# A change to a kernel

A Trainium2 kernel in raw Bass. Each change is traced through the code before it is run; then its result is given, and at the end why.

## The inputs

From the reference program:

~~~python
kernel_name = 'mk_prb_d1_jaxref_r8_70d9e1'
~~~

The reference program's inputs, by name, type and shape:

~~~text
L0_attn_hidden_states: float32 [1, 2048, 256]
L0_attn_Wq: float32 [256, 256]
L0_attn_bq: float32 [256]
L0_attn_Wk: float32 [256, 256]
L0_attn_bk: float32 [256]
L0_attn_Wv: float32 [256, 256]
L0_attn_bv: float32 [256]
L0_attn_Wo: float32 [256, 256]
L0_attn_bo: float32 [256]
L0_ffn_router_w: float32 [8, 256]
L0_ffn_gate_w: float32 [8, 176, 256]
L0_ffn_up_w: float32 [8, 176, 256]
L0_ffn_down_w: float32 [8, 256, 176]
~~~

## The kernel

This version passes the check below. Parts that the changes do not touch are left out, as marked.

~~~python
from contextlib import ExitStack
import concourse.bass as bass
from concourse import mybir
ALU = mybir.AluOpType
ACT = mybir.ActivationFunctionType
AX = mybir.AxisListType
F32 = mybir.dt.float32
BF16 = mybir.dt.bfloat16
I32 = mybir.dt.int32
U32 = mybir.dt.uint32
P = 128
S, HID, HEADS = 2048, 256, 16
DH = HID // HEADS
NT = S // P
HC = HID // P
START = -(-S // 10)
RECENT = S // 4
NK = START + RECENT
E, I = 8, 176
IH = I // 2
EPS = 1e-5
SCALE = DH ** -0.5
NSLOT = NT + E - 1
QB = 512
NQB = S // QB
CHUNKS = [(0, P, 0), (P, START - P, 1)] + [
    (START + P * j, P, (S - RECENT) // P + j) for j in range(RECENT // P)]
NCH = len(CHUNKS)
KR = 6 * DH
KM = KR + 2
UNITS = NCH * NQB
RING = 3
VW = 32
LOADS = 12 * 16
ORDER = 2 * ("SMSSMSMP" + "SMSSMSMP" + "SMSSMSP")
assert (ORDER.count("S"), ORDER.count("M"), ORDER.count("P")) == (UNITS, NT, NCH)
ROUNDS = (HEADS - 4) // RING
XR = 4
XB = 6
XROUNDS = (NSLOT - 1 - XB) // XR
XE = XB + XR * XROUNDS
assert XE - XB == NT
EARLY_MAX = 6 * 512
FIRST_AT = {0: EARLY_MAX, 1: 0, 2: 1024, 3: EARLY_MAX}
C_ID, C_TRI, C_ONE, C_CNT = 0, P, 2 * P, 3 * P
C_REV = C_CNT + NT
C_SLOT = C_REV + E
C_END = C_SLOT + NSLOT
def layer(nc, x_d, wqk_d, wv_d, wo_d, bqk_d, bvo_d, rt_d, gu_d, dn_d, tab_d, const_d,
          q_dram, k_dram, o_dram, sum_dram, recip_dram, xs_dram, y_dram, out_d):
    with ExitStack() as ctx:
        def sb(name, shape, dt=F32):
            return ctx.enter_context(nc.sbuf_tensor(name, shape, dt))
        def sem(name):
            return ctx.enter_context(nc.semaphore(name))
# ... lines 56 to 76 left out
        v_op = [sb(f"v_op{n}", [P, NCH * VW]) for n in range(RING)]
        o_st = [sb(f"o_st{n}", [P, QB]) for n in range(RING)]
        sum_c = sb("sum_c", [P, RING, NT])
        recip_c = sb("recip_c", [P, RING, NT])
        parts = sb("parts", [P, 2, 3, 2, QB], BF16)
        zeros = sb("zeros", [P, HID])
        stats = sb("stats", [P, NT, 6])
        mv = sb("mv", [P, NT, 2])
        var = sb("var", [P, NT])
        std = sb("std", [P, NT])
        rstd = sb("rstd", [P, NT])
        mx = sb("mx", [P, RING, NT])
        neg = sb("neg", [P, RING, 2 * NT], BF16)
        neg_row = sb("neg_row", [2 * NT, RING, P], BF16)
        id16 = sb("id16", [P, P], BF16)
        te = {n: sb("te_" + n, [P, NT, E]) for n in
              ("logit", "best", "rev", "hot", "gone", "rest", "offs", "rank", "row", "mine")}
        tk = {n: sb("tk_" + n, [P, NT]) for n in
              ("top", "pick", "second", "gap", "ratio", "denom", "weight", "row")}
        scan = [o_st[1 + n // 2][:, QB // 2 * (n % 2):QB // 2 * (n % 2) + QB // 2].rearrange(
            "p (e t) -> p e t", e=E) for n in range(4)] + [sb("scan4", [P, E, 2 * NT])]
        more = sb("more", [P, E, NT])
        tiles = [sb(f"tiles{n}", [P, 2 * E]) for n in range(4)]
        first_row = sb("first_row", [P, E])
        past = sb("past", [P, NSLOT, E - 1])
        expert_f = sb("expert_f", [P, NSLOT])
        expert = sb("expert", [P, NSLOT], I32)
        row_of = sb("row_of", [P, NT], U32)
        ys = [sb(f"ys{n}", [P, HID]) for n in range(XR)]
        temps = probs[:, :, :].rearrange("p r n -> p (r n)")
        xsT, th, ga, hid, hidT = [], [], [], [], []
        at = 0
        for n in range(2):
            for group, rows, size in ((xsT, P, HC * P), (th, P, I), (ga, P, I), (hid, P, I)):
                group.append(temps[0:rows, at:at + size])
                at += size
            hidT.append((temps[:, at:at + 2 * P] if n == 0 else zeros)[0:IH, :])
            at += 2 * P if n == 0 else 0
        logits_T = o_st[0]
        xs = [o_st[n // 2][:, HID * (n % 2):HID * (n % 2) + HID] for n in range(XR)]
        last_recip = o_st[1]
        prob = [probs[:, 0, :], dn[:, 0:S], probs[:, 1, :], probs[:, 2, :],
                wqk[:].rearrange("p w n -> p (w n)"), gu[:, 0:S]]
        ps = ctx.enter_context(nc.psum_tensor("ps", [P, 8 * 512], F32))
        def bank(n):
            return ps[:, 512 * n:512 * n + 512]
        turned_neg = ps[0:2 * NT, 2048 - P // 2:2048].bitcast(BF16)
        early_turned_neg = ps[0:2 * NT, 4096 - P // 2:4096].bitcast(BF16)
        ident, tri, ones = (const[:, c:c + P] for c in (C_ID, C_TRI, C_ONE))
        x_in = [sem(f"x_in{g}") for g in range(4)]
        const_in, wqk_in, tab_in = sem("const_in"), sem("wqk_in"), sem("tab_in")
        wv_in, rt_in, expert_w_in, wo_in = (sem(n) for n in ("wv_in", "rt_in", "expert_w_in", "wo_in"))
        dve_step = sem("dve_step")
        var_ready, std_ready, xn_ready = sem("var_ready"), sem("std_ready"), sem("xn_ready")
        xT_in_psum, xnT_ready = sem("xT_in_psum"), sem("xnT_ready")
        logits_ready, logits_read = sem("logits_ready"), sem("logits_read")
        logits_T_ready, logits_T_copied = sem("logits_T_ready"), sem("logits_T_copied")
        hot_ready, rank_ready, rank_read = sem("hot_ready"), sem("rank_ready"), sem("rank_read")
        gap_ready, ratio_ready, route_ready = sem("gap_ready"), sem("ratio_ready"), sem("route_ready")
        proj_ready, proj_read = sem("proj_ready"), sem("proj_read")
        turned_ready, hi_ready, rest_ready, mid_ready, lo_ready = (
            sem(n) for n in ("turned_ready", "hi_ready", "rest_ready", "mid_ready", "lo_ready"))
        lo_on_pool = sem("lo_on_pool")
        parts_stored = [sem(f"parts_stored{n}") for n in range(2)]
        v_in_psum, v_read = sem("v_in_psum"), sem("v_read")
        zero_ready, ones_ready, id16_ready = sem("zero_ready"), sem("ones_ready"), sem("id16_ready")
        zero_filled, scattered, residual_ready = (
            sem(n) for n in ("zero_filled", "scattered", "residual_ready"))
        xs_first = sem("xs_first")
        xs_in = [sem(f"xs_in{n}") for n in range(XR)]
        ys_stored = [sem(f"ys_stored{n}") for n in range(XR)]
        xs_turned, xsT_ready, gu_done, tanh_done, half_done, hid_done = (
            sem(n) for n in ("xs_turned", "xsT_ready", "gu_done", "tanh_done", "half_done", "hid_done"))
        hid_turned, hidT_ready, down_done, ys_ready = (
            sem(n) for n in ("hid_turned", "hidT_ready", "down_done", "ys_ready"))
        gathered = sem("gathered")
        qk_loaded, v_loaded = sem("qk_loaded"), sem("v_loaded")
        last_q_loaded = sem("last_q_loaded")
        max_scored, max_reduced = sem("max_scored"), sem("max_reduced")
        neg_hi, neg_ready, neg_turned, neg_copied, neg_loaded = (
            sem(n) for n in ("neg_hi", "neg_ready", "neg_turned", "neg_copied", "neg_loaded"))
        scored, exp_done, pv_done, o_copied, o_stored = (
            sem(n) for n in ("scored", "exp_done", "pv_done", "o_copied", "o_stored"))
        attn_in = [sem(f"attn_in{n}") for n in range(3)]
        last_in = [sem(f"last_in{b}") for b in range(NQB)]
        last_inverted = sem("last_inverted")
        sum_stored, sum_in, recip_done, recip_stored = (
            sem(n) for n in ("sum_stored", "sum_in", "recip_done", "recip_stored"))
        attn_ready, out_proj, y_added, out_ready, out_stored = (
            sem(n) for n in ("attn_ready", "out_proj", "y_added", "out_ready", "out_stored"))
        PROJ = [(0, 0, START, 0), (0, S - RECENT, RECENT, START)] + [
            (1, QB * b, QB, QB * b) for b in range(NQB)]
        NPROJ = len(PROJ)
        LAST = NPROJ - 1
        PBANKS = [(0, 1), (2, 3), (5, 6), (0, 1), (2, 3), (6, 7)]
        VBANKS = (4, 7, 4, 7, 4, 5)
        LOW_ON_POOL = (3, 4, 5)
        V_AFTER = {1: (0, 1), 3: (2, 3), 4: (4, 5)}
        V_READ_AT = {2: (0, 1), 3: (2, 3), 4: (4, 5)}
        RANK_AT = 1
        def wait_lowest(engine, u):
            if u in LOW_ON_POOL:
                engine.wait_ge(lo_on_pool, LOW_ON_POOL.index(u) + 1)
            else:
                engine.wait_ge(lo_ready, u + 1 - len([n for n in LOW_ON_POOL if n < u]))
        def form_lowest(engine, u):
            n, r = PROJ[u][2], u % RING
            engine.wait_ge(mid_ready, u + 1)
            engine.tensor_tensor(parts[:, u % 2, 2, :, 0:n], rot[:, r, 1:4:2, 0:n], parts[:, u % 2, 1, :, 0:n],
                                 ALU.subtract).then_inc(lo_on_pool if u in LOW_ON_POOL else lo_ready, 1)
        block = ctx.enter_context(nc.Block())
        @block.sync
        def _(sp):
            xv = x_d.rearrange("(t p) d -> p t d", p=P)
            for g in range(4):
                sp.dma_start(x_sb[:, 4 * g:4 * g + 4, :], xv[:, 4 * g:4 * g + 4, :]).then_inc(x_in[g], 16)
                if g == 0:
                    sp.dma_start(const[:], const_d).then_inc(const_in, 16)
                    sp.dma_start(rt[:], rt_d).then_inc(rt_in, 16)
            sp.wait_ge(x_in[3], 16)
            sp.dma_start(wqk[:, 0:2, :].rearrange("p w n -> p (w n)"), wqk_d).then_inc(wqk_in, 16)
            sp.dma_start(bqk[:], bqk_d).then_inc(wqk_in, 16)
            sp.dma_start(tab[:].rearrange("p a n -> p (a n)"), tab_d).then_inc(tab_in, 16)
            sp.dma_start(wv[:], wv_d).then_inc(wv_in, 16)
            sp.dma_start(bvo[:], bvo_d.broadcast_to([P, 2 * HID])).then_inc(wv_in, 16)
            def store_part(u, part):
                is_q, t0, n, c0 = PROJ[u]
                if part < 2:
                    sp.wait_ge((hi_ready, mid_ready)[part], u + 1)
                else:
                    wait_lowest(sp, u)
                dst = (q_dram if is_q else k_dram)[part, :, c0:c0 + n].rearrange("(p two) n -> p two n", two=2)
                sp.dma_start(dst, parts[:, u % 2, part, :, 0:n]).then_inc(parts_stored[u % 2], 16)
            sp.wait_ge(ones_ready, 1)
            sp.dma_start(gu[:], gu_d).then_inc(expert_w_in, 16)
            sp.dma_start(dn[:], dn_d).then_inc(expert_w_in, 16)
            sp.dma_start(wo[:], wo_d).then_inc(wo_in, 16)
            for u in range(LAST):
                for part in range(3):
                    store_part(u, part)
            def load_q(h, slot, term, c0, c1, done):
                part = (0, 0, 0, 1, 1, 2)[term]
                sp.dma_start(q_op[slot][DH * term:DH * term + DH, c0:c1],
                             q_dram[part, bass.ds(h * DH, DH), c0:c1]).then_inc(done, 16)
            def load_term(h, slot, term, queries=S):
                load_q(h, slot, term, 0, queries, qk_loaded)
                part = (0, 1, 2, 0, 1, 0)[term]
                sp.dma_start(k_op[slot][DH * term:DH * term + DH, :],
                             k_dram[part, bass.ds(h * DH, DH), :]).then_inc(qk_loaded, 16)
            def load_head(h, slot, queries=S):
                for term in range(6):
                    load_term(h, slot, term, queries)
            def load_xs(t, slot):
                sp.dma_start(xs[slot], xs_dram[bass.ds(t * P, P), :]).then_inc(xs_in[slot], 16)
            def store_ys(t, slot):
                sp.wait_ge(ys_ready, t + 1)
                sp.dma_start(y_dram[bass.ds(t * P, P), :], ys[slot][:]).then_inc(ys_stored[slot], 16)
            def expert_step(t, slot, load=True, store=True):
                if load:
                    sp.wait_ge(xs_turned, t + 1)
                    load_xs(t + XR, slot)
                if store:
                    store_ys(t - 2, (slot - 2) % XR)
            for t in range(3 * XR):
                expert_step(t, t % XR, store=t >= 2)
                if t == 1:
                    for n in range(2):
                        sp.wait_ge(parts_stored[n], 48 * len(range(n, LAST, 2)))
                    load_head(0, 0, S - QB)
                if t == 5:
                    store_part(LAST, 0)
                    store_part(LAST, 1)
                if t == 6:
                    store_part(LAST, 2)
                if t == 8:
                    sp.wait_ge(parts_stored[LAST % 2], 48 * len(range(LAST % 2, NPROJ, 2)))
                    for term in range(6):
                        load_q(0, 0, term, S - QB, S, last_q_loaded)
                if t >= 9:
                    for term in (2 * (t - 9), 2 * (t - 9) + 1):
                        load_term(1, 1, term)
            with sp.Fori(3, (NSLOT - XR) // XR) as i:
                for j in range(XR):
                    expert_step(i * XR + j, j)
            tail = range((NSLOT - XR) // XR * XR, NSLOT + 2)
            for t in tail[:-2]:
                expert_step(t, t % XR, load=t + XR < NSLOT)
            def load_neg(h, slot):
                sp.wait_ge(neg_copied, h + 1)
                sp.dma_start(q_op[slot][KR:KM, :].rearrange("s (t p) -> s t p", p=P),
                             neg_row[:, slot, :]).then_inc(neg_loaded, 16)
            def store_o(h, slot):
                sp.wait_ge(o_copied, h + 1)
                sp.dma_start(sum_dram[bass.ds(h, 1), :].rearrange("a (b n) -> (a b) n", b=NQB),
                             o_st[slot][DH:P:VW, :]).then_inc(sum_stored, 16)
                for b in range(NQB):
                    sp.dma_start(o_dram[bass.ds(h * DH, DH), QB * b:QB * b + QB],
                                 o_st[slot][VW * b:VW * b + DH, :]).then_inc(o_stored, 16)
                sp.wait_ge(sum_stored, (h + 1) * 16)
                sp.dma_start(sum_c[:, slot, :], sum_dram[bass.ds(h, 1), :].rearrange("a (p f) -> (a p) f", p=P)
                             ).then_inc(sum_in, 16)
            def store_recip(h, slot):
                sp.wait_ge(recip_done, h + 1)
                sp.dma_start(recip_dram[bass.ds(h, 1), :].rearrange("a (p f) -> (a p) f", p=P),
                             recip_c[:, slot, :]).then_inc(recip_stored, 16)
            def head_step(h, k, first=False, load=True, turn=True):
                if load:
                    if not first:
                        sp.wait_ge(scored, h * UNITS)
                    load_head(h + 2, (k + 2) % RING)
                if not first:
                    store_o(h - 1, (k - 1) % RING)
                if turn:
                    load_neg(h + 1, (k + 1) % RING)
                if not first:
                    store_recip(h - 1, (k - 1) % RING)
            def load_attn(h0, h1, done):
                m, p0, p1 = h0 * DH // P, h0 * DH % P, (h1 - 1) * DH % P + DH
                sp.wait_ge(o_stored, 16 * NQB * h1)
                sp.dma_start(attnT[p0:p1, m, :], o_dram[h0 * DH:h1 * DH, :]).then_inc(done, 16)
                sp.wait_ge(recip_stored, 16 * h1)
                for h in range(h0, h1):
                    sp.dma_start(recips[h * DH % P:h * DH % P + DH, m, :],
                                 recip_dram[h:h + 1, :].broadcast_to([DH, S])).then_inc(done, 16)
            load_neg(0, 0)
            for t in tail[-2:]:
                expert_step(t, t % XR, load=False)
            head_step(0, 0, first=True)
            head_step(1, 1)
            with sp.Fori(0, ROUNDS) as i:
                for j in range(RING):
                    head_step(i * RING + 2 + j, (2 + j) % RING)
            load_attn(0, HEADS // 2, attn_in[0])
            head_step(14, 2, load=False)
            load_attn(HEADS // 2, HEADS - 2, attn_in[1])
            head_step(15, 0, load=False, turn=False)
            load_attn(HEADS - 2, HEADS - 1, attn_in[2])
            sp.wait_ge(o_copied, HEADS)
            for b in range(NQB):
                sp.dma_start(attnT[P - DH:P, HC - 1, QB * b:QB * b + QB],
                             o_st[0][VW * b:VW * b + DH, :]).then_inc(last_in[b], 16)
            sp.wait_ge(last_inverted, 1)
            for b in range(NQB):
                sp.dma_start(recips[P - DH:P, HC - 1, QB * b:QB * b + QB],
                             last_recip[VW * b + DH:VW * b + 2 * DH, :]).then_inc(last_in[b], 16)
            ov = out_d.rearrange("(t p) d -> p t d", p=P)
            for pair in range(NT // 2):
                sp.wait_ge(out_ready, pair + 1)
                sp.dma_start(ov[:, 2 * pair:2 * pair + 2, :], x_sb[:, 2 * pair:2 * pair + 2, :]
                             ).then_inc(out_stored, 16)
            sp.wait_ge(out_stored, 16 * (NT // 2))
        @block.gpsimd
        def _(pool):
# ... lines 330 to 350 left out
            def copy_v(h, slot):
                pool.tensor_copy(v_op[slot][:], v_all[:, bass.ds(h * (NCH * VW), NCH * VW)]
                                 ).then_inc(v_loaded, 1)
# ... lines 354 to 357 left out
            for n in range(XR):
                pool.wait_ge(ys_stored[n], 16 * len(range(n, NSLOT, XR)))
            for t in range(NT):
                pool.indirect_dma_start(
# ... lines 362 to 367 left out
            ins.then_inc(residual_ready, 1)
            with pool.Fori(1, 5) as i:
                for k in range(RING):
                    pool.wait_ge(pv_done, (i * RING + (k - 2)) * NCH)
# ... lines 372 to 375 left out
        def _(pe):
# ... lines 377 to 388 left out
            for b in range(NQB):
                pe.wait_ge(xnT_ready, 2 * b + 2)
                for m in range(HC):
                    ins = pe.matmul(bank(4)[VW * b:VW * b + VW, :], rt[:, VW * m:VW * m + VW],
                                    xnT[:, m, QB * b:QB * b + QB], start=m == 0, stop=m == HC - 1)
            ins.then_inc(logits_T_ready, 1)
            pe.wait_ge(logits_T_copied, 1)
            for j in range(QB // P):
                ins = pe.transpose(bank(7)[:, P * j:P * j + P], logits_T[:, P * j:P * j + P], ident)
            ins.then_inc(logits_ready, 1)
            def project_v(c):
                c0, rows, tile = CHUNKS[c]
                if c == 0:
                    pe.wait_ge(wv_in, 32)
# ... lines 403 to 412 left out
            pe.wait_ge(wqk_in, 32)
            for u, (is_q, t0, n, c0) in enumerate(PROJ):
                if u == RANK_AT:
                    pe.wait_ge(hot_ready, 1)
                    hot = te["hot"][:].rearrange("p t e -> p (t e)")
                    pe.matmul(bank(7)[:, 0:NT * E], tri, hot, start=True, stop=True)
                    pe.matmul(bank(7)[:, NT * E:2 * NT * E], ones, hot, start=True,
                              stop=True).then_inc(rank_ready, 1)
                if RING <= u < LAST:
                    pe.wait_ge(proj_read, 4 * (u - RING + 1))
                if u == LAST:
                    pe.wait_ge(v_read, 4)
                for odd in range(2):
                    for m in range(HC):
                        ins = pe.matmul(bank(PBANKS[u][odd])[:, 0:n],
                                        wqk[:, is_q, HID * m + P * odd:HID * m + P * odd + P],
                                        xnT[:, m, t0:t0 + n], start=m == 0, stop=m == HC - 1)
                ins.then_inc(proj_ready, 1)
                for c in V_AFTER.get(u, ()):
                    project_v(c)
            def turn_rows(t, slot, rnd):
                if isinstance(t, int) and t < XR:
                    pe.wait_ge(xs_first, 16 * XR)
                else:
                    pe.wait_ge(xs_in[slot], rnd * 16)
                if not isinstance(t, int) or t > 0:
                    pe.wait_ge(xsT_ready, t)
                for m in range(HC):
                    ins = pe.transpose(bank(2)[:, P * m:P * m + P], xs[slot][:, P * m:P * m + P], ident)
                ins.then_inc(xs_turned, 1)
            def gate_up(t, b, free=True):
                e = pe.value_load(expert[0:1, bass.ds(t, 1)], min_val=0, max_val=E - 1)
                pe.wait_ge(xsT_ready, t + 1)
                if free:
                    pe.wait_ge(hid_done, t - 1)
                for m in range(HC):
                    ins = pe.matmul(bank(b)[:, 0:2 * I], xsT[b][:, P * m:P * m + P],
                                    gu[:, bass.ds(e * (HC * 2 * I) + 2 * I * m, 2 * I)],
                                    start=m == 0, stop=m == HC - 1)
                ins.then_inc(gu_done, 1)
            def down(t, b, free=True):
                e = pe.value_load(expert[0:1, bass.ds(t, 1)], min_val=0, max_val=E - 1)
                pe.wait_ge(hidT_ready, t + 1)
                if free:
                    pe.wait_ge(ys_ready, t - 1)
                for m in range(2):
                    ins = pe.matmul(bank(4 + b)[:, 0:HID], hidT[b][:, P * m:P * m + P],
                                    dn[:, bass.ds(e * (2 * HID) + HID * m, HID)],
                                    start=m == 0, stop=m == 1)
                ins.then_inc(down_done, 1)
            def turn_hidden(t, b):
                pe.wait_ge(hid_done, t + 1)
                if not isinstance(t, int) or t > 0:
                    pe.wait_ge(hidT_ready, t)
                for m in range(2):
                    ins = pe.transpose(bank(3)[0:IH, P * m:P * m + P], hid[b][:, IH * m:IH * m + IH], ident)
                ins.then_inc(hid_turned, 1)
            def early_max_tile(t):
                pe.wait_ge(max_reduced, t)
                for c0, n in ((0, 512), (512, NK - 512)):
                    ins = pe.matmul(ps[:, EARLY_MAX + c0:EARLY_MAX + c0 + n], q_op[0][0:KR, bass.ds(t * P, P)],
                                    k_op[0][0:KR, c0:c0 + n], start=True, stop=True)
                ins.then_inc(max_scored, 1)
            def max_tile(h, t, slot, at=None):
                pe.wait_ge(max_reduced, h * NT + t - 1)
                if at is None:
                    at = 1024 * (t % 2)
                    if t == 3:
                        pe.wait_ge(neg_copied, h)
                    if t == 1:
                        turn_neg(h - 1, (slot - 1) % RING)
                for c0, n in ((0, 512), (512, NK - 512)):
                    ins = pe.matmul(ps[:, at + c0:at + c0 + n], q_op[slot][0:KR, P * t:P * t + P],
                                    k_op[slot][0:KR, c0:c0 + n], start=True, stop=True)
                ins.then_inc(max_scored, 1)
            def turn_neg(h, slot, into=turned_neg):
                pe.wait_ge(neg_ready, h + 1)
                pe.transpose(into, neg[:, slot, :], id16[:]).then_inc(neg_turned, 1)
            def expert_step(s, j, rnd):
                static = isinstance(s, int)
                if not static or s < NSLOT:
                    gate_up(s, j % 2, not static or s >= 2)
                if not static or XB <= s < XE:
                    early_max_tile(s - XB)
                elif s == XE:
                    turn_neg(0, 0, early_turned_neg)
                if not static or s + 1 < NSLOT:
                    turn_rows(s + 1, (j + 1) % XR, rnd)
                if not static or s >= 2:
                    down(s - 2, j % 2, not static or s >= 4)
                if static and s == XE + 1:
                    pe.wait_ge(qk_loaded, 2 * LOADS)
                    pe.wait_ge(neg_copied, 1)
                    max_tile(1, 0, 1, FIRST_AT[0])
                if not static or 1 <= s <= NSLOT:
                    turn_hidden(s - 1, (j + 1) % 2)
                if static and s == XE + 1:
                    max_tile(1, 1, 1, FIRST_AT[1])
                if static and s == XE + 2:
                    max_tile(1, 2, 1, FIRST_AT[2])
            pe.wait_ge(proj_read, 4 * LAST)
            pe.wait_ge(v_read, NCH)
            pe.wait_ge(expert_w_in, 32)
            turn_rows(0, 0, 0)
            for s in range(XB):
                expert_step(s, s % XR, (s + 1) // XR)
            pe.wait_ge(qk_loaded, LOADS)
            pe.wait_ge(proj_read, 4 * NPROJ)
            with pe.Fori(0, XROUNDS - 1) as i:
                for j in range(XB, XB + XR):
                    expert_step(i * XR + j, j % XR, i + (j + 1) // XR)
            pe.wait_ge(last_q_loaded, 6 * 16)
            for s in range(XE - XR, XE):
                expert_step(s, s % XR, (s + 1) // XR)
            for s in range(XE, NSLOT + 2):
                expert_step(s, s % XR, (s + 1) // XR)
            def pv(h, c, slot, head0=False):
                rows = CHUNKS[c][1]
                pe.wait_ge(exp_done, h * UNITS + NQB * (c + 1))
                if c == 0:
                    pe.wait_ge(v_loaded, h + 1)
                    if not head0:
                        pe.wait_ge(o_copied, h)
                for b in range(NQB):
                    ins = pe.matmul(bank(7)[VW * b:VW * b + VW, :], v_op[slot][0:rows, VW * c:VW * c + VW],
                                    prob[c][0:rows, QB * b:QB * b + QB],
                                    start=c == 0, stop=c == NCH - 1)
                ins.then_inc(pv_done, 1)
            def head_step(h, k, first=False, rest_of_next=True, start_after=True):
                u = j = p = 0
                for what in ORDER:
                    if what == "S":
                        c, b = divmod(u, NQB)
                        c0, rows, _ = CHUNKS[c]
                        if not (first and u < RING):
                            pe.wait_ge(exp_done, h * UNITS + u - (RING - 1))
                        if u == 0:
                            pe.wait_ge(neg_loaded, (h + 1) * 16)
                        pe.matmul(bank(4 + u % RING)[0:rows, :], k_op[k][:, c0:c0 + rows],
                                  q_op[k][:, QB * b:QB * b + QB], start=True, stop=True).then_inc(scored, 1)
                        u += 1
                    elif what == "M":
                        if j < NT // 2 and rest_of_next:
                            max_tile(h + 1, NT // 2 + j, (k + 1) % RING)
                        if j >= NT // 2 and start_after:
                            if j == NT // 2:
                                pe.wait_ge(qk_loaded, (h + 3) * LOADS)
                            max_tile(h + 2, j - NT // 2, (k + 2) % RING)
                        if j == NT // 2 + 1 and rest_of_next and not start_after:
                            pe.wait_ge(max_reduced, (h + 2) * NT)
                            turn_neg(h + 1, (k + 1) % RING)
                        j += 1
                    else:
                        if p > 0:
                            pv(h, p - 1, k, first)
                        elif not first:
                            pv(h - 1, NCH - 1, (k - 1) % RING)
                        p += 1
            pe.wait_ge(ones_ready, RING + 1)
            pe.wait_ge(hidT_ready, NSLOT)
            pe.wait_ge(ys_ready, NSLOT)
            for t in range(3, NT // 2):
                max_tile(1, t, 1, FIRST_AT.get(t, 1024 * (t % 2)))
            head_step(0, 0, first=True)
            head_step(1, 1)
            with pe.Fori(0, ROUNDS) as i:
                for j in range(RING):
                    head_step(i * RING + 2 + j, (2 + j) % RING)
            head_step(14, 2, start_after=False)
            head_step(15, 0, rest_of_next=False, start_after=False)
            pv(15, NCH - 1, 0)
            def out_tile(t, m):
                pe.wait_ge(attn_ready, NQB * m + t // 4 + 1)
                ins = pe.matmul(ps[:, HID * t:HID * t + HID], attnT[:, m, P * t:P * t + P],
                                wo[:, HID * m:HID * m + HID], start=m == 0 and t % 2 == 0,
                                stop=m == HC - 1, skip_group_check=True)
                if m == HC - 1 and t % 2 == 1:
                    ins.then_inc(out_proj, 1)
            pe.wait_ge(wo_in, 16)
            pe.wait_ge(neg_copied, HEADS)
            for m in range(HC):
                for t in range(NT):
                    if m == 0 and t == NT // 2:
# ... lines 596 to 599 left out
        def _(dve):
            steps = [0]
            def step(ins):
                steps[0] += 1
                ins.then_inc(dve_step, 1)
            def settle():
                dve.wait_ge(dve_step, steps[0])
            def moments(g):
                dve.wait_ge(x_in[g], 16)
                for t in range(4 * g, 4 * g + 4):
                    step(dve.bn_stats(stats[:, t, :], x_sb[:, t, :]))
                settle()
                for t in range(4 * g, 4 * g + 4):
                    step(dve.bn_aggr(mv[:, t, :], stats[:, t, :]))
                settle()
                dve.tensor_scalar(var[:, 4 * g:4 * g + 4], mv[:, 4 * g:4 * g + 4, 1], EPS, None,
                                  ALU.add).then_inc(var_ready, 1)
            def normalize(g):
                dve.wait_ge(std_ready, g + 1)
                step(dve.reciprocal(rstd[:, 4 * g:4 * g + 4], std[:, 4 * g:4 * g + 4]))
                settle()
                for t in range(4 * g, 4 * g + 4):
                    ins = dve.tensor_scalar(xn[:, t, :], x_sb[:, t, :], mv[:, t, 0:1], rstd[:, t:t + 1],
                                            ALU.subtract, ALU.mult)
                ins.then_inc(xn_ready, 1)
# ... lines 625 to 633 left out
            def over_tokens(ap):
                return ap.rearrange("p (a e) -> p a e", a=1).broadcast_to([P, NT, E])
            def over_experts(ap):
                return ap.rearrange("p (t a) -> p t a", a=1).broadcast_to([P, NT, E])
# ... lines 638 to 708 left out
            def products(u, first=0, end=4):
                is_q, t0, n, c0 = PROJ[u]
                r = u % RING
                dve.wait_ge(proj_ready, u + 1)
                if u >= RING:
                    wait_lowest(dve, u - RING)
                for into, odd, fn in ((0, 0, 0), (1, 1, 1), (2, 0, 1), (3, 1, 0))[first:end]:
                    col = HC * is_q + odd
                    ins = dve.scalar_tensor_tensor(rot[:, r, into, 0:n], bank(PBANKS[u][odd])[:, 0:n],
                                                   bqk[:, col:col + 1], tab[:, fn, t0:t0 + n],
                                                   ALU.add, ALU.mult)
                    ins.then_inc(proj_read, 1)
            def turn(u):
                n, r = PROJ[u][2], u % RING
                dve.wait_ge(proj_read, 4 * (u + 1))
                dve.tensor_tensor(rot[:, r, 0, 0:n], rot[:, r, 0, 0:n], rot[:, r, 1, 0:n], ALU.subtract
                                  ).then_inc(turned_ready, 1)
                dve.tensor_tensor(rot[:, r, 2, 0:n], rot[:, r, 2, 0:n], rot[:, r, 3, 0:n], ALU.add
                                  ).then_inc(turned_ready, 1)
            def rest(u):
                n, r = PROJ[u][2], u % RING
                dve.wait_ge(turned_ready, 2 * (u + 1))
                dve.wait_ge(hi_ready, u + 1)
                dve.tensor_tensor(rot[:, r, 1:4:2, 0:n], rot[:, r, 0:4:2, 0:n], parts[:, u % 2, 0, :, 0:n],
                                  ALU.subtract).then_inc(rest_ready, 1)
            v_view = v_all[:].rearrange("p (h c w) -> p h c w", h=HEADS, c=NCH)
            def add_bv(c):
                rows = CHUNKS[c][1]
                dve.wait_ge(v_in_psum, c + 1)
                dve.tensor_tensor(v_view[0:rows, :, c, 0:DH],
                                  bank(VBANKS[c])[0:rows, 0:HID].rearrange("p (h d) -> p h d", h=HEADS),
                                  bvo[0:rows, 0:HID].rearrange("p (h d) -> p h d", h=HEADS),
                                  ALU.add).then_inc(v_read, 1)
# ... lines 742 to 744 left out
            dve.wait_ge(wv_in, 32)
            for u in range(LAST + 1):
                if u == RANK_AT - 1:
                    route()
                if u < LAST:
                    products(u)
                if u > 0:
                    rest(u - 1)
                if u < LAST:
                    turn(u)
                if u > 0 and u - 1 not in LOW_ON_POOL:
# ... lines 756 to 758 left out
            def early_reduce_tile(t):
                dve.wait_ge(max_scored, t + 1)
                dve.tensor_reduce(mx[:, 0, bass.ds(t, 1)], ps[:, EARLY_MAX:EARLY_MAX + NK], AX.X, ALU.max
                                  ).then_inc(max_reduced, 1)
            def reduce_tile(h, t, slot, at=None):
                dve.wait_ge(max_scored, h * NT + t + 1)
                if at is None:
                    at = 1024 * (t % 2)
                dve.tensor_reduce(mx[:, slot, t:t + 1], ps[:, at:at + NK], AX.X, ALU.max
                                  ).then_inc(max_reduced, 1)
            def negate(h, slot):
                dve.wait_ge(max_reduced, (h + 1) * NT)
                dve.tensor_scalar(neg[:, slot, 0:NT], mx[:, slot, :], -1.0, None, ALU.mult
                                  ).then_inc(neg_hi, 1)
                dve.wait_ge(neg_hi, h + 1)
                dve.scalar_tensor_tensor(neg[:, slot, NT:2 * NT], mx[:, slot, :], -1.0,
                                         neg[:, slot, 0:NT], ALU.mult, ALU.subtract
                                         ).then_inc(neg_ready, 1)
            def copy_neg(h, slot, early=False, early0=False):
                dve.wait_ge(neg_turned, h + 1)
                if not early:
                    dve.wait_ge(neg_loaded, (h - 2) * 16)
                dve.tensor_copy(neg_row[:, slot, :], early_turned_neg if early0 else turned_neg
                                ).then_inc(neg_copied, 1)
            def expert_step(s, b):
                static = isinstance(s, int)
                if not static:
                    early_reduce_tile(s - XB)
                if not static or s < NSLOT:
                    dve.wait_ge(tanh_done, s + 1)
                    if not static or s >= 2:
                        dve.wait_ge(hid_done, s - 1)
                    dve.scalar_tensor_tensor(ga[b], th[b], 1.0, bank(b)[:, 0:I], ALU.add, ALU.mult
                                             ).then_inc(half_done, 1)
                    dve.wait_ge(half_done, s + 1)
                    if not static or s >= 2:
                        dve.wait_ge(hid_turned, s - 1)
                    dve.scalar_tensor_tensor(hid[b], ga[b], 0.5, bank(b)[:, I:2 * I], ALU.mult, ALU.mult
                                             ).then_inc(hid_done, 1)
                if not static or 1 <= s <= NSLOT:
                    dve.wait_ge(hid_turned, s)
                    if not static or s >= 3:
                        dve.wait_ge(down_done, s - 2)
                    dve.tensor_copy(hidT[1 - b], bank(3)[0:IH, 0:2 * P]).then_inc(hidT_ready, 1)
            for s in range(XB):
                expert_step(s, s % 2)
                if s < 2:
                    products(LAST, 2 * s, 2 * s + 2)
                elif s == 2:
                    turn(LAST)
                elif s == 3:
                    rest(LAST)
            with dve.Fori(0, XROUNDS) as i:
                for j in range(XB, XB + XR):
                    expert_step(i * XR + j, j % 2)
            negate(0, 0)
            for s in range(XE, NSLOT + 1):
                expert_step(s, s % 2)
                if s == XE:
                    copy_neg(0, 0, early=True, early0=True)
            def invert(h, slot):
                dve.wait_ge(sum_in, (h + 1) * 16)
                if not (isinstance(h, int) and h == 0):
                    dve.wait_ge(recip_stored, h * 16)
                dve.reciprocal(recip_c[:, slot, :], sum_c[:, slot, :]).then_inc(recip_done, 1)
            def head_step(h, k, rest_of_next=True, start_after=True, early=False):
                if rest_of_next:
                    for t in range(NT // 2, NT):
# ... lines 827 to 841 left out
            head_step(1, 1, early=True)
            with dve.Fori(0, ROUNDS) as i:
                for j in range(RING):
                    head_step(i * RING + 2 + j, (2 + j) % RING)
            head_step(14, 2, start_after=False)
            def divide(m, p0, p1, b, done=None):
                rows = slice(p0, p1)
                cols = slice(QB * b, QB * b + QB)
                ins = dve.tensor_tensor(attnT[rows, m, cols], attnT[rows, m, cols], recips[rows, m, cols],
                                        ALU.mult)
                if done is not None:
                    ins.then_inc(done, 1)
            dve.wait_ge(attn_in[0], 16 * (1 + HEADS // 2))
            for b in range(NQB):
# ... lines 856 to 878 left out
        def _(act):
            def root(g):
                act.wait_ge(var_ready, g + 1)
                act.activation(std[:, 4 * g:4 * g + 4], var[:, 4 * g:4 * g + 4], ACT.Sqrt
                               ).then_inc(std_ready, 1)
            def copy_xT(pair):
                act.wait_ge(xT_in_psum, pair + 1)
                act.copy(xnT[:, :, 2 * P * pair:2 * P * pair + 2 * P],
                         bank(pair % 4).rearrange("p (m n) -> p m n", m=HC)).then_inc(xnT_ready, 1)
# ... lines 888 to 898 left out
            def highest(u):
                n, r = PROJ[u][2], u % RING
                act.wait_ge(turned_ready, 2 * (u + 1))
                if u >= 2:
                    act.wait_ge(parts_stored[u % 2], 48 * (u // 2))
                act.copy(parts[:, u % 2, 0, :, 0:n], rot[:, r, 0:4:2, 0:n]).then_inc(hi_ready, 1)
            def middle(u):
                n, r = PROJ[u][2], u % RING
                act.wait_ge(rest_ready, u + 1)
                act.copy(parts[:, u % 2, 1, :, 0:n], rot[:, r, 1:4:2, 0:n]).then_inc(mid_ready, 1)
            for u in range(LAST - 1):
                highest(u)
                middle(u)
            highest(LAST - 1)
            def copy_rows(t, b, static_first=False):
                act.wait_ge(xs_turned, t + 1)
                if not static_first:
                    act.wait_ge(gu_done, t - 1)
                act.copy(xsT[b], bank(2)[:, 0:HC * P]).then_inc(xsT_ready, 1)
            def expert_step(s, j, rnd):
                static = isinstance(s, int)
                b = j % 2
                if not static or s < NSLOT:
                    act.wait_ge(gu_done, s + 1)
                    if not static or s >= 2:
                        act.wait_ge(half_done, s - 1)
                    act.activation(th[b], bank(b)[:, 0:I], ACT.Tanh, scale=0.5).then_inc(tanh_done, 1)
                if not static or s + 1 < NSLOT:
                    copy_rows(s + 1, 1 - b, static and s + 1 < 2)
                if not static or s >= 2:
                    slot = (j - 2) % XR
                    act.wait_ge(down_done, s - 1)
                    if not static or rnd > 0:
                        act.wait_ge(ys_stored[slot], rnd * 16)
                    act.copy(ys[slot][:], bank(4 + b)[:, 0:HID]).then_inc(ys_ready, 1)
            copy_rows(0, 0, True)
            middle(LAST - 1)
            wait_lowest(act, 3)
            for s in range(XB):
                expert_step(s, s % XR, (s - 2) // XR)
                if s == 3:
                    highest(LAST)
                if s == 4:
                    middle(LAST)
            with act.Fori(0, XROUNDS) as i:
                for j in range(XB, XB + XR):
                    expert_step(i * XR + j, j % XR, i + (j - 2) // XR)
            for s in range(XE, NSLOT + 2):
                expert_step(s, s % XR, (s - 2) // XR)
            def copy_o(h, slot):
                act.wait_ge(pv_done, (h + 1) * NCH)
                if not (isinstance(h, int) and h == 0):
                    act.wait_ge(o_stored, h * (16 * NQB))
                act.copy(o_st[slot][:], bank(7)).then_inc(o_copied, 1)
            def head_step(h, k, first=False):
                for u in range(UNITS):
                    c, b = divmod(u, NQB)
                    rows = CHUNKS[c][1]
                    if b == 0 and not first:
                        act.wait_ge(pv_done, h * NCH + (c + 1 - NCH))
                    act.wait_ge(scored, h * UNITS + u + 1)
                    act.activation(prob[c][0:rows, QB * b:QB * b + QB], bank(4 + u % RING)[0:rows, :],
                                   ACT.Exp, scale=SCALE).then_inc(exp_done, 1)
                    if u == NQB and not first:
                        copy_o(h - 1, (k - 1) % RING)
            head_step(0, 0, first=True)
            head_step(1, 1)
            with act.Fori(0, ROUNDS) as i:
                for j in range(RING):
                    head_step(i * RING + 2 + j, (2 + j) % RING)
# ... lines 969 to 971 left out
def _tables():
    import numpy as np
    f = np.float32
    theta = f(1.0) / np.power(f(10000.0), np.arange(0, DH, 2, dtype=f) / f(DH))
    angle = np.arange(S, dtype=f)[:, None] * theta[None, :]
    sin, cos = np.sin(angle).T, np.cos(angle).T
    tab = np.stack([np.tile(cos, (P // (DH // 2), 1)), np.tile(sin, (P // (DH // 2), 1))], axis=1)
# ... lines 979 to 986 left out
def kernel(L0_attn_hidden_states, L0_attn_Wq, L0_attn_bq, L0_attn_Wk, L0_attn_bk, L0_attn_Wv, L0_attn_bv,
           L0_attn_Wo, L0_attn_bo, L0_ffn_router_w, L0_ffn_gate_w, L0_ffn_up_w, L0_ffn_down_w):
    import numpy as np
    import concourse.bacc as bacc
    from concourse.bass_utils import run_bass_kernel_spmd
    split = np.arange(HID).reshape(-1, 2).T.reshape(-1)
    def turned(w):
        w = np.asarray(w)
        return w.T.reshape(HC, P, -1).transpose(1, 0, 2).reshape(P, -1)
    def column(b):
        return np.asarray(b).reshape(HC, P).T
# ... lines 998 to 1015 left out
    arrays = {n + "_in": np.ascontiguousarray(a) for n, a in arrays.items()}
    nc = bacc.Bacc("TRN2", target_bir_lowering=False, num_devices=1)
    ins = [nc.dram_tensor(n, a.shape, F32, kind="ExternalInput").ap() for n, a in arrays.items()]
    scratch = [nc.dram_tensor(n, shape, dt, kind="Internal").ap() for n, shape, dt in (
# ... lines 1020 to 1023 left out
    out = nc.dram_tensor("out", (S, HID), F32, kind="ExternalOutput").ap()
# ... lines 1025 to 1028 left out
~~~

## The check

Each version is built for the chip and then run in the instruction-level simulator with its race detector on. The run must end, and the outputs must be finite and agree with the reference within bounds. A version can fail by a data race, a semaphore race, a deadlock, NaN or inf, wrong values, a read of memory that it has not written, or a refusal by the build. The simulator fills memory that was never written with NaN and refuses most reads of bytes that still belong to an earlier tile.

## Change 1, to the kernel above

~~~diff
--- before.py
+++ after.py
@@ -239,7 +239,7 @@
                     store_ys(t - 2, (slot - 2) % XR)
             for t in range(3 * XR):
                 expert_step(t, t % XR, store=t >= 2)
-                if t == 1:
+                if t == 3:
                     for n in range(2):
                         sp.wait_ge(parts_stored[n], 48 * len(range(n, LAST, 2)))
                     load_head(0, 0, S - QB)
@@ -479,7 +479,7 @@
                     at = 1024 * (t % 2)
                     if t == 3:
                         pe.wait_ge(neg_copied, h)
-                    if t == 1:
+                    if t == 3:
                         turn_neg(h - 1, (slot - 1) % RING)
                 for c0, n in ((0, 512), (512, NK - 512)):
                     ins = pe.matmul(ps[:, at + c0:at + c0 + n], q_op[slot][0:KR, P * t:P * t + P],
~~~

### Trace

1. The hunks.
 - Hunk 1 (SP queue): the block that waits on `parts_stored[0..1]` and calls `load_head(0, 0, S - QB)` moves from after `expert_step(1)` to after `expert_step(3)`. It touches `q_op[0]`, `k_op[0]`, `qk_loaded`, `parts_stored`, and by position `xs_turned` and `ys_ready`.
 - Hunk 2 (PE queue, `max_tile` with `at is None`): `turn_neg(h - 1, ...)` moves from tile t=1 to t=3, after `if t == 3: pe.wait_ge(neg_copied, h)`. It touches `turned_neg` (last columns of bank 3), `neg_ready`, `neg_turned`, `neg_copied`.

2. Hunk 1, can SP reach t=3 before PE needs the load? PE first waits for it at `pe.wait_ge(qk_loaded, LOADS)`, after `for s in range(XB)`, that is after steps 0..5. SP at t=3 needs `xs_turned >= 4` (turn_rows(3), in PE step 2) and, for `store_ys(1)`, `ys_ready >= 2` (down(1), in PE step 3, then ACT step 3). Neither depends on `qk_loaded`. In PE step 5, `turn_rows(6, 2, 1)` needs `xs_in[2] >= 16`, issued by SP at t=2, before the moved block. `turn_rows(4)` and `turn_rows(5)` use the loads of t=0 and t=1. No cycle is found.

3. Hunk 1, are the counts still exact? LAST = 5, so the waits are `parts_stored[0] >= 144` (u = 0, 2, 4) and `parts_stored[1] >= 96` (u = 1, 3). Part stores for u=5 are issued at t=5 and t=6, still later than t=3, so they cannot help fill 96. ACT's `highest(LAST)` at s=3 waits for `parts_stored[1] >= 96`, whose stores were issued before the loop. The move does not starve it.

4. Hunk 1, can increments of `qk_loaded` be mixed? Head 0 gives 12 DMAs, 192 = LOADS. Head 1's loads start at t=9, which needs `xs_turned >= 10`, from PE step 8. That step stands behind the `qk_loaded` wait of 192, so head 1 cannot supply those counts. The q columns 0:1536 and all k come from u = 0..4, covered by the two waits. Hunk 1 closes.

5. Hunk 2, which calls take the changed branch? `max_tile(1, 0..2, ...)` in the expert tail passes FIRST_AT values. `max_tile(1, t, 1, FIRST_AT.get(...))` for t = 3..7 also passes `at`. In `head_step`, `max_tile(h + 1, NT // 2 + j, ...)` has t = 8..15, where neither condition holds. The branch matters in `max_tile(h + 2, j - NT // 2, ...)`, t = 0..7, with no `at`. Its first use is head_step(0), h argument 2.

6. Who turns head 0? `turn_neg(0, 0, early_turned_neg)` at s == XE. This makes `neg_turned` 1, `copy_neg(0, ...)` follows, and `neg_copied` becomes 1. The later `pe.wait_ge(neg_copied, 1)` is met and the expert phase ends normally.

7. head_step(0), PE, by hand. M entries j = 0..7 score tiles 8..15 of head 1. At j=8, `qk_loaded >= 3 * LOADS` is waited for; SP's head_step(0, first=True) issues `load_head(2, 2)` before its `load_neg(1, 1)`, so that can be met. j=8, 9, 10 are max_tile(2, 0), (2, 1), (2, 2). Previously (2, 1) issued `turn_neg(1, 1)`; now nothing does. j=11 is max_tile(2, 3): PE runs `pe.wait_ge(neg_copied, 2)`.

8. Can `neg_copied` reach 2? The only increment printed is in `copy_neg`, behind `dve.wait_ge(neg_turned, h + 1)`. For h=1 this needs `neg_turned >= 2`. The second increment of `neg_turned` is `turn_neg(1, 1)`, which now sits on the same PE queue immediately after the wait. The other `turn_neg` call, in head_step for `not start_after`, belongs to head 14 and is later still. The DVE head_step is partly left out, but wherever it calls `copy_neg(1, 1)`, the wait inside that function is printed. So PE waits for DVE's copy, and the copy waits for a transpose behind PE's wait.

9. Others stop too: SP's `load_neg(1, 1)` needs `neg_copied >= 2`, and the scores of head 1 need `neg_loaded >= 32`. No engine can break the cycle.

10. Would bank 3 also conflict? `turned_neg` is at columns 1984:2048, while tile 3 writes 1024:1741. The question is moot, since PE never gets past the wait.

11. Weighing: the SP move is sound. The PE move puts the producer of `neg_turned` behind the wait for its own consumer, at the fourth tile of head 2, on every schedule. The forecast is a hang.

Verdict before the run: it deadlocks (chance of passing: 1 in 100).

### Result

The version deadlocked.

~~~text
DeadlockException: Deadlock detected!
simulate(): machine quiescent with 24 timeline(s) still parked — deadlock:
  core 0 I-1992: parked on SemWait { wait: SyncWait { sync_type: semaphore, id: 173, ant_name: Some("neg_copied"), wait_mode: sem_ge_imm, wait_value: Some(2), wait_reg: None }, receive_overhead_ns: 12 }
  core 0 I-243: parked on SemWait { wait: SyncWait { sync_type: semaphore, id: 173, ant_name: Some("neg_copied"), wait_mode: sem_ge_imm, wait_value: Some(2), wait_reg: None }, receive_overhead_ns: 0 }
  core 0 I-3541: parked on SemWait { wait: SyncWait { sync_type: semaphore, id: 172, ant_name: Some("neg_turned"), wait_mode: sem_ge_imm, wait_value: Some(2), wait_reg: None }, receive_overhead_ns: 7 }
[cut]
~~~

## Trying a fix

Step 8 found this fault: the message shows waits on `neg_copied` for 2 and on `neg_turned` for 2, the cycle named there; the rest is cut. The repair must issue `turn_neg` before PE's `neg_copied` wait. Swapping them within tile 3 keeps the move.

~~~diff
--- before.py
+++ after.py
@@ -479,7 +479,6 @@
                     at = 1024 * (t % 2)
                     if t == 3:
+                        turn_neg(h - 1, (slot - 1) % RING)
                         pe.wait_ge(neg_copied, h)
-                    if t == 3:
-                        turn_neg(h - 1, (slot - 1) % RING)
                 for c0, n in ((0, 512), (512, NK - 512)):
                     ins = pe.matmul(ps[:, at + c0:at + c0 + n], q_op[slot][0:KR, P * t:P * t + P],
~~~

At tile 3 the transpose now raises `neg_turned` before PE waits for the copy. Tile 1 has been reduced by then, and tile 3's matmuls still wait for `neg_copied`, so bank 3 is kept in order. The risk is in the left-out DVE lines: a `copy_neg` placed before the reduction of tile 1 would close a new cycle. Tile 1 follows the original transpose directly into bank 3, so a copy after its reduction is likely. Chance of passing: 84 in 100.

The patched version passed the check.

The run confirms that with `turn_neg` ahead of `pe.wait_ge(neg_copied, h)` the version ends without deadlock or race; it was not run on a chip. The patch cures the fault and keeps both moves. It gives up the tiles that PE could issue between the transpose and the wait, since PE now waits straight after the transpose. The forecast guessed where the left-out DVE lines call `copy_neg`; the pass shows that their order closes no cycle.

## Why change 1 failed

The deciding rule comes from the code: a queue cannot pass its own unmet wait, so no increment that this wait depends on may come from a later instruction of that queue. Before the change the transpose stood at tile 1, two tiles ahead of the wait at tile 3, which protected these lines. A chip would hang too: the Trainium skill's page on debugging hangs names an unsatisfiable set of semaphore waits as a usual cause, though this was not run on one.

The trace in hindsight. The trace's forecast was right, and steps 7 and 8 decided it. Step 8 did not see where DVE calls `copy_neg(1, 1)`, since that part of `head_step` is left out, but the parked wait for `neg_turned` at 2 agrees with it. The patched version ran to its end with the moved head 0 load in place, as steps 2 to 4 argued. Step 10's question about bank 3 has an answer for the patched order: at tile 3 PE has already waited for the reduction of tile 1, the last score tile in that bank, and it waits for the copy before tile 3 writes there. The check reported no race.

To carry over. When an instruction that starts a handshake is moved later on its queue, check that it has not passed any wait of that queue that depends on its increment, with the semaphore values worked out for each kind of trip that takes the branch, the first included.
